# A change to a kernel

A Trainium2 kernel in raw Bass. Each change is traced through the code before it is run; then its result is given, and at the end why.

## The kernel

This version passes the check below. Parts that the changes do not touch are left out, as marked.

~~~python
from contextlib import ExitStack
import concourse.bass as bass
from concourse import mybir
F32 = mybir.dt.float32
BF16 = mybir.dt.bfloat16
U8 = mybir.dt.uint8
ALU = mybir.AluOpType
ACT = mybir.ActivationFunctionType
P = 128
EPS = 1e-5
DT_MIN, DT_MAX = 0.001, 0.1
def mamba_and_binary_mlp_block(nc: bass.Bass, x, norm_w, ffn_w, in_w, conv_w, conv_b, dt_w, dt_b, b_w, c_w,
                               a_log, out_w, gate_w, up_w, down_w, k0, k1, k2, s0, s1, s2, out):
    B, T, D = x.shape
    E = in_w.shape[1] // 2
    N = a_log.shape[0]
    I = gate_w.shape[1]
    H1, H2 = k0.shape[1], k1.shape[1]
    EH = E // P
    IH = I // P
    NJ = T // P
# ... lines 22 to 27 stand in the diff
    TC = 16
    NC = T // TC
    HALF = B // 2
    HQ = Q // 2
    HROW = P // 2
    PROWS = NP * NP * 2
    UROWS = NP * NP * HALF
# ... lines 35 to 38 left out
    STEPS = 2 * TC
    LAG = 3
    TS = 2
    NDEC = 6
# ... lines 43 to 49 left out
    GT = TG // TC
    GTOK = GT * P
    u_stage = nc.dram_tensor("u_stage", (B, NP, T, E), BF16, kind="Internal").ap()
    dt_stage = nc.dram_tensor("dt_stage", (2, T // TS, Q, TS, E), F32, kind="Internal").ap()
    b_stage = nc.dram_tensor("b_stage", (B, NP, NP, T, 2 * N), BF16, kind="Internal").ap()
    with ExitStack() as ctx:
        def sb(name, shape, dt=F32):
            return ctx.enter_context(nc.sbuf_tensor(name, shape, dt))
        def sem(name):
# ... lines 59 to 65 stand in the diff
        w_up = sb("w_up", [P, I])
        w_down = sb("w_down", [P, IH, D])
        nw_col = sb("nw_col", [P, 1])
        fw_col = sb("fw_col", [P, 1])
        cb_col = sb("cb_col", [P, EH])
        a_col = sb("a_col", [P, 3])
        s_col = sb("s_col", [P, 3])
        s_fold = sb("s_fold", [P, 2])
        silu_z = sb("silu_z", [P, EH, B, T])
# ... lines 75 to 91 stand in the diff
            settle(eng)
            for s, v in waits:
# ... lines 94 to 151 stand in the diff
            stats = pb("stats", [P, 2, NJ, 6])
# ... lines 153 to 159 stand in the diff
            u_tok = pb("u_tok", [P, NJ, E])
            u_rest = pb("u_rest", [P, NJ, E])
            b_tok = pb("b_tok", [P, NJ, N])
            b_rest = pb("b_rest", [P, NJ, N])
            u_parts = pb("u_parts", [P, 2, NP, NJ, E], BF16)
            b_parts = pb("b_parts", [P, 2, NP, NJ, 2 * N], BF16)
            names = ("stats_ready moments_ready rms_ready normed_ready normed_t_ready n_feat_ready "
# ... lines 167 to 173 stand in the diff
                def run(q, bb):
                    def at(stage, d):
                        sq, sbb = q + (bb + d) // 2, (bb + d) % 2
# ... lines 177 to 202 stand in the diff
                        sp.dma_start(dt_stage[bb, :, q].rearrange("(p c) s e -> p c (s e)", s=TS, p=P),
                                     dt_tok[:, bb].rearrange("p (c s) e -> p c (s e)", s=TS)
                                     ).then_inc(S[f"dt_stored{bb}"], 16)
                        for parts, stage, i0, i1, ready in (
                                [(u_parts, u_stage[n], 0, 2, "u_mid_ready")]
                                + [(b_parts, b_stage[n, i], 0, NP, "b_split") for i in range(NP)]
                                + [(u_parts, u_stage[n], 2, 3, "u_split")]):
                            wait_all(sp, [(S[ready], n + 1)])
                            sp.dma_start(stage[i0:i1].rearrange("i (p j) e -> p i (j e)", j=NJ),
                                         parts[:, bb, i0:i1].rearrange("p i j e -> p i (j e)")
# ... lines 213 to 227 stand in the diff
                        after(pool, "normed_ready", n, back=1)
                        var = mean_var[:, bb, :, 1]
                        steps = [
                            lambda: nc.gpsimd.tensor_tensor(nrm[:, 0], var, eps_t[:], ALU.add),
                            lambda: nc.gpsimd.tensor_tensor(nrm[:, 1], nrm[:, 0], mhalf[:], ALU.pow),
                            lambda: nc.gpsimd.tensor_tensor(nrm[:, 2], var, nrm[:, 1], ALU.mult),
# ... lines 234 to 240 left out
                        nc.gpsimd.tensor_tensor(nrm[:, 5], nrm[:, 4], nrm[:, 1], ALU.mult).then_inc(S["rms_ready"], 1)
# ... lines 242 to 247 left out
                    def first_rest(q, bb):
# ... lines 249 to 251 left out
                        nc.gpsimd.tensor_tensor(u_rest[:], u_tok[:], u_parts[:, bb, 0], ALU.subtract
                                                ).then_inc(S["u_r1_ready"], 1)
                    def second_rest(q, bb):
                        n = q * 2 + bb
                        after(pool, "u_mid_ready", n)
                        nc.gpsimd.tensor_tensor(u_parts[:, bb, 2], u_rest[:], u_parts[:, bb, 1], ALU.subtract
                                                ).then_inc(S["u_split"], 1)
                    def slot(at):
                        at(norms, 1)
                        at(first_rest, -2)
# ... lines 262 to 298 stand in the diff
                        if isinstance(n, int) and n == 0:
                            pe.wait_ge(weights, NWEIGHTS)
                        after(pe, "xc_ready", n)
                        after(pe, "v_ready", n, back=1)
                        for j in range(NJ):
                            for h in range(EH):
# ... lines 305 to 308 left out
                    def bc_products(q, bb):
                        n = q * 2 + bb
                        after(pe, "u_ready", n, back=1)
                        if isinstance(n, int) and n == 0:
                            pe.wait_ge(S["cb_placed"], 1)
                        for h in range(EH):
# ... lines 315 to 321 stand in the diff
                                ps[:, BT, j * P:(j + 1) * P],
                                cb_feat[:, bb, bass.ds(q, 1), j:T:NJ].rearrange("n o t -> n (o t)"), ident[:])
                        m.then_inc(S["b_proj_ready"], 1)
                        for j in range(NJ):
                            for h in range(EH):
                                m = nc.tensor.transpose(
                                    ps[:, XCT + j // 2, (j % 2) * E + h * P:(j % 2) * E + (h + 1) * P],
                                    xc_feat[:, bb, h, j:T:NJ], ident[:])
                        m.then_inc(S["xc_t_ready"], 1)
                    def slot(at):
                        at(dt_products, -1)
                        at(transpose_normed, 0)
# ... lines 334 to 349 stand in the diff
                        n = q * 2 + bb
                        after(act, "xc_t_ready", n, back=2)
                        for h in range(EH):
                            act.wait_ge(S["xc_proj_ready"], n * EH + h + 1)
# ... lines 354 to 363 stand in the diff
                        nc.scalar.copy(cb_feat[:, bb, bass.ds(q, 1), :].rearrange("p o t -> p (o t)"),
                                       ps[:, CB, :]).then_inc(S["c_ready"], 1)
                    def dt_exp(q, bb):
                        n = q * 2 + bb
                        after(act, "v_ready", n)
                        nc.scalar.activation(soft[:, 0], soft[:, 0], ACT.Exp).then_inc(S["exp_ready"], 1)
                    def dt_log(q, bb):
# ... lines 371 to 378 stand in the diff
                                                        ("b", b_tok, b_parts, "b_copied")):
                            after(act, ready, n)
                            nc.scalar.copy(half(kind, parts, bb, 0), tok[:]).then_inc(S[kind + "_hi_ready"], 1)
                    def half(kind, parts, bb, i):
# ... lines 383 to 388 stand in the diff
                    def slot(at):
                        at(first_parts, -2)
                        at(normed_to_sbuf, 0)
                        at(c_to_sbuf, -1)
                        at(dt_exp, -1)
                        at(second_parts, -2)
# ... lines 395 to 408 stand in the diff
                        after(dve, "stats_ready", n)
                        nc.vector.memset(wait_mark[:], 0.0)
# ... lines 411 to 418 stand in the diff
                        after(dve, "normed_t_ready", n, back=2)
                        for j in range(NJ):
                            m = nc.vector.tensor_scalar(normed[:, bb, j], token_tile(n, j), mean_var[:, bb, j, 0:1],
                                                        nrm[:, 5, j:j + 1], ALU.subtract, ALU.mult)
                        m.then_inc(S["normed_ready"], 1)
                    def dt_bias(q, bb):
                        n = q * 2 + bb
                        after(dve, "tok_proj_ready", n)
                        if isinstance(n, int) and n == 0:
                            dve.wait_ge(weights, NWEIGHTS)
# ... lines 429 to 433 left out
                    def b_to_sbuf(q, bb):
# ... lines 435 to 437 left out
                        nc.vector.tensor_copy(b_tok[:], ps[:, BT, :].rearrange("p (j n) -> p j n", j=NJ)[:, :, 1 - bb:P:2]
                                              ).then_inc(S["b_copied"], 1)
                    def exp_to_p(q, bb):
# ... lines 441 to 443 left out
                        nc.vector.tensor_scalar(soft[:, 1], soft[:, 0], 1.0, None, ALU.min).then_inc(S["w1_step"], 1)
                        dve.wait_ge(S["w1_step"], n + 1)
# ... lines 446 to 465 left out
                    def first_rests(q, bb):
# ... lines 467 to 469 left out
                        nc.vector.tensor_tensor(b_rest[:], b_tok[:], b_parts[:, bb, 0, :, bb:P:2], ALU.subtract
                                                ).then_inc(S["b_r1_ready"], 1)
# ... lines 472 to 486 left out
                    def prepare_scan():
                        dve.wait_ge(const_done, 1)
# ... lines 489 to 510 stand in the diff
            a_ready = sem("a_ready")
            x_in = pb("x_in", [P, GT, D])
            y_tok = pb("y_tok", [P, GT, E])
# ... lines 514 to 522 left out
            base = pb("base", [P, GT, D])
# ... lines 524 to 534 left out
            G = {n: sem(n) for n in names.split()}
# ... lines 536 to 555 left out
            def after(eng, name, g, per=1, back=0):
                if isinstance(g, int) and g - back < 0:
                    return
                eng.wait_ge(G[name], (g - back + 1) * per)
            def columns(ap, part, steps):
                n = ap.shape[-1] // len(steps)
# ... lines 562 to 569 stand in the diff
            self_decayed = [sem(f"self_decayed{p}") for p in range(Q // 2)]
            acc_decayed = sem("acc_decayed")
            self_input = sem("self_input")
            acc_state = sem("acc_state")
            self_state = [sem(f"self_state{p}") for p in range(Q // 2)]
            acc_copied = sem("acc_copied")
            contracted = sem("contracted")
            y_kept = sem("y_kept")
            c_placed = sem("c_placed")
            SELFP, FA, ACCP, YP, FB = 0, 2, 3, 6, 7
# ... lines 580 to 598 left out
            def wait_step(eng, s, t):
                if known(t) and t < 0:
                    return
                eng.wait_ge(s, t + 1)
            with nc.Block() as block:
                @block.sync
                def _(sp):
                    def load_dt(c, slot, waits):
                        wait_all(sp, waits)
                        for bb in range(2):
                            sp.dma_start(decay[bb:P:2, slot].rearrange("n q t e -> n (q t e)"),
# ... lines 610 to 640 stand in the diff
                        for j in range(GT):
                            sp.dma_start(x_in[:, j, :], x[:, bass.ds(g * TG + j * TC, TC), :]
                                         ).then_inc(G["f_x_loaded"], 16)
                    def store(g):
                        wait_all(sp, [(G["f_result"], g + 1)])
# ... lines 646 to 648 left out
                    def body(i, m, last=False):
                        t0 = i * STEPS
                        def next_dt(*done):
                            for k in done:
                                if not (last and k // TS + NDEC - 1 >= BTS):
                                    load_dt(i * BTS + k // TS + NDEC - 1, (m * BTS + k // TS - 1) % NDEC,
# ... lines 655 to 665 stand in the diff
                        next_dt(*range(8, 13, TS))
# ... lines 667 to 677 stand in the diff
                    with sp.Fori(1, (BODIES - 1) // CYCLE) as r:
                        for m in range(CYCLE):
# ... lines 680 to 683 left out
                    sp.wait_ge(G["f_stored"], 16 * GT * NG)
                @block.gpsimd
                def _(pool):
                    def decay_self(i, k, m):
                        t = i * STEPS + k
                        if k % 2 == 0:
                            pool.wait_ge(decay_ready, i * (STEPS // 2) + k // 2 + 1)
                        if known(t) and t == 0:
                            pool.wait_ge(start_zeroed, 1)
                        for p in range(HQ):
                            wait_step(pool, self_state[p], t - 1)
                            nc.gpsimd.tensor_tensor(decayed[:, p], decay[:, dec_slot(m, k), p, k % TS, :],
                                                    state[:, (k - 1) % RING, p * E:(p + 1) * E], ALU.mult
                                                    ).then_inc(self_decayed[p], 1)
                    def finish(g, k):
                        if k == K_RSTD_SUM:
                            after(pool, "f_mv_ready", g)
                            after(pool, "f_xn_ready", g, back=1)
                            nc.gpsimd.tensor_tensor(f_nrm[:, 0], f_mv[:, :, 1], eps_t[:, 0:GT], ALU.add
                                                    ).then_inc(G["f_rstd_sum"], 1)
                        if k == K_RSTD:
                            after(pool, "f_rstd_sum", g)
                            nc.gpsimd.tensor_tensor(f_nrm[:, 1], f_nrm[:, 0], mhalf[:, 0:GT], ALU.pow
                                                    ).then_inc(G["f_rstd_ready"], 1)
                        if k == K_RRMS_SUM:
                            after(pool, "f_sumsq_ready", g)
                            after(pool, "f_n2_ready", g, back=1)
                            nc.gpsimd.tensor_tensor(f_nrm[:, 2], sumsq[:], inv_d[:, 0:GT], ALU.mult
                                                    ).then_inc(G["f_mean_square"], 1)
                            after(pool, "f_mean_square", g)
                            nc.gpsimd.tensor_tensor(f_nrm[:, 2], f_nrm[:, 2], eps_t[:, 0:GT], ALU.add
                                                    ).then_inc(G["f_rrms_sum"], 1)
                        if k == K_RRMS:
                            after(pool, "f_rrms_sum", g)
                            nc.gpsimd.tensor_tensor(f_nrm[:, 3], f_nrm[:, 2], mhalf[:, 0:GT], ALU.pow
                                                    ).then_inc(G["f_rrms_ready"], 1)
                        if k == K_BASE:
                            after(pool, "f_x1_ready", g)
                            after(pool, "f_result", g, back=1)
                            nc.gpsimd.tensor_tensor(base[:], x_in[:], x1[:], ALU.add).then_inc(G["f_base"], 1)
                    def step(i, k, m, r):
                        decay_self(i, k, m)
                        finish_groups(finish, i, k)
                    chunks(pool, step)
                    finish_last(finish)
                @block.tensor
# ... lines 730 to 736 stand in the diff
                        return slice(f * HROW, f * HROW + UROWS)
                    def acc_matmul(m, k, p):
                        cb, kk = (k // TC) % 2, k % TC
                        return nc.tensor.matmul(ps[:, acc_bank(m, k), p * E:(p + 1) * E],
                                                b_rows[rows(1), cb, p, kk, :], moving[rows(1), cb, kk, :],
                                                start=False, stop=False, skip_group_check=True)
                    def self_matmul(k, p):
                        cb, kk = (k // TC) % 2, k % TC
                        return nc.tensor.matmul(ps[:, SELFP + k % 2, p * E:(p + 1) * E], b_rows[rows(0), cb, p, kk, :],
                                                moving[rows(0), cb, kk, :], start=True, stop=True)
                    def wait_chunk(i, k):
                        cb, kk = (k // TC) % 2, k % TC
                        if kk == 0:
                            pe.wait_ge(chunk_loaded[cb], (i + k // STEPS + 1) * (16 * LOADS))
                            pe.wait_ge(b_loaded[cb], (i + k // STEPS + 1) * (16 * Q))
# ... lines 752 to 756 left out
                    def products(i, k, m):
# ... lines 758 to 763 left out
                        for p in range(HQ):
                            acc = acc_matmul(m, k, p)
                            if p == HQ - 1:
                                acc.then_inc(acc_state, 1)
# ... lines 768 to 771 left out
                    def contract(i, k):
# ... lines 773 to 775 left out
                        cb, kk = (k // TC) % 2, k % TC
# ... lines 777 to 886 left out
                def _(act):
                    act.wait_ge(weights, NWEIGHTS)
                    nc.scalar.activation(a_col[:, 1:2], a_col[:, 0:1], ACT.Exp).then_inc(a_exp, 1)
                    act.wait_ge(a_exp, 1)
                    nc.scalar.mul(a_col[:, 2:3], a_col[:, 1:2], -1.0).then_inc(a_ready, 1)
                    act.wait_ge(a_ready, 1)
                    def exp_decay(i, k, m, r):
# ... lines 894 to 899 left out
                        pair = decay[:, slot, :, ts:ts + 2, :].rearrange("p q t e -> p q (t e)")
                        nc.scalar.activation(pair, pair, ACT.Exp, scale=a_col[:, 2:3]).then_inc(decay_ready, 1)
# ... lines 902 to 907 left out
                    def copy_state(i, k, m):
# ... lines 909 to 911 left out
                        act.wait_ge(acc_state, t + 2)
# ... lines 913 to 961 left out
                def _(dve):
                    nc.vector.memset(state[:, RING - 1, 0:SELF], 0.0).then_inc(start_zeroed, 1)
                    def step(i, k, m, r):
                        t = i * STEPS + k
                        if k % 2 == 0:
                            dve.wait_ge(decay_ready, i * (STEPS // 2) + k // 2 + 1)
                        dve.wait_ge(acc_state, t + 1)
# ... lines 969 to 986 left out
                    def binary_weights(k):
                        if k == 10:
                            dve.wait_ge(weights, NWEIGHTS)
                            nc.vector.tensor_scalar(s_fold[:], s_col[:, 1:3], 2.0, None, ALU.mult).then_inc(bin_step, 1)
                        if k == 12:
                            dve.wait_ge(bin_loaded, 16 * 3)
                            nc.vector.tensor_tensor(w0[:], k0_raw[:, 0, :], k0_raw[:, 1, :], ALU.subtract).then_inc(bin_step, 1)
                        if k == 14:
                            nc.vector.tensor_scalar(w2[:], k2_raw[:], 2.0, -1.0, ALU.mult, ALU.add).then_inc(bin_step, 1)
                        if k == 16:
                            dve.wait_ge(bin_step, 3)
                            nc.vector.tensor_scalar(w0[:], w0[:], 2.0, None, ALU.mult).then_inc(bin_ready, 1)
                        if k == 18:
                            nc.vector.tensor_scalar(w2[:], w2[:], s_fold[:, 1:2], None, ALU.mult).then_inc(bin_ready, 1)
                        if k == 20:
                            nc.vector.tensor_scalar(w1[:], k1_raw[:], 2.0, -1.0, ALU.mult, ALU.add).then_inc(bin_ready, 1)
                    def keep_y(chunk, g, cb):
                        dve.wait_ge(contracted, (chunk + 1) * TC)
                        after(dve, "f_y_t_ready", g, back=1)
                        nc.vector.tensor_copy(y_tok[:, cb], ps[:, YP, 0:E]).then_inc(y_kept, 1)
                    def finish(g, k):
# ... lines 1008 to 1062 left out
                        if k == K_HID:
# ... lines 1064 to 1066 left out
                            nc.vector.scalar_tensor_tensor(gate[:].rearrange("p h t -> p (h t)"),
                                                           gate[:].rearrange("p h t -> p (h t)"), 0.5, ps[:, FA, :],
                                                           ALU.mult, ALU.mult).then_inc(G["f_hid_ready"], 1)
# ... lines 1070 to 1120 left out
~~~

## The check

Each version is built for the chip and then run in the instruction-level simulator with its race detector on. The run must end, and the outputs must be finite and agree with the reference within bounds. A version can fail by a data race, a semaphore race, a deadlock, NaN or inf, wrong values, a read of memory that it has not written, or a refusal by the build. The simulator fills memory that was never written with NaN and refuses most reads of bytes that still belong to an earlier tile.

## Change 1, to the kernel above

~~~diff
--- before.py
+++ after.py
@@ -22,6 +22,7 @@
     NP = 3
     Q = B // 2
     TAPS = conv_w.shape[0]
+    XB = B // 2
     PAD_L = (TAPS - 1) // 2
     TPAD = T + TAPS - 1
     assert D == P and 2 * N == P and T % P == 0
@@ -59,7 +60,7 @@
             return ctx.enter_context(nc.semaphore(name))
         ps = ctx.enter_context(nc.psum_tensor("ps", [P, 8, 512], F32))
         ident = sb("ident", [P, P])
-        zero_w = sb("zero_w", [P, P])
+        zero_b = sb("zero_b", [P, E], BF16)
         mhalf = sb("mhalf", [P, NJ])
         w_out = sb("w_out", [P, EH, D])
         w_gate = sb("w_gate", [P, I])
@@ -75,17 +76,26 @@
         cb_feat = sb("cb_feat", [P, 2, Q, T])
         b_rows = sb("b_rows", [P, 2, HQ, TC, P], BF16)
         c_cols = sb("c_cols", [P, 2, Q, TC * 2 * TC])
+        moving = sb("moving", [P, 2, TC, E], BF16)
+        k0_raw = sb("k0_raw", [P, 2, H1], U8)
+        k1_raw = sb("k1_raw", [P, H1 // P, H2], U8)
+        k2_raw = sb("k2_raw", [P, H2 // P, D], U8)
         wait_mark = sb("wait_mark", [P, 1])
+        table_mark = sb("table_mark", [P, 1])
         inv_d = sb("inv_d", [P, NJ])
         eps_t = sb("eps_t", [P, NJ])
         parity = sb("parity", [P, 2])
         first_weights = sem("first_weights")
         weights = sem("weights")
+        bin_loaded = sem("bin_loaded")
+        chunk_loaded = [sem("chunk_loaded0"), sem("chunk_loaded1")]
+        b_loaded = [sem("b_loaded0"), sem("b_loaded1")]
+        rows_zeroed = sem("rows_zeroed")
+        const_set = sem("const_set")
         const_zero = sem("const_zero")
         const_done = sem("const_done")
         taps_ready = sem("taps_ready")
-        x_first_loaded = sem("x_first_loaded")
-        x_rest_loaded = sem("x_rest_loaded")
+        x_loaded = [sem(f"x_loaded{k}") for k in range(B // 2)]
         def settle(eng):
             eng.wait_ge(weights, NWEIGHTS)
         def wait_all(eng, waits):
@@ -94,58 +104,50 @@
                 if not (isinstance(v, int) and v <= 0):
                     eng.wait_ge(s, v)
         c1 = ctx.enter_context(ExitStack())
-        x_tok = c1.enter_context(nc.sbuf_tensor("x_tok", [P, B, NJ, D], F32))
+        x_tok = c1.enter_context(nc.sbuf_tensor("x_tok", [P, XB, NJ, D], F32))
         w_in = c1.enter_context(nc.sbuf_tensor("w_in", [P, 2 * E], F32))
         w_tap = c1.enter_context(nc.sbuf_tensor("w_tap", [P, TAPS, E], F32))
         w_dt = c1.enter_context(nc.sbuf_tensor("w_dt", [P, EH, E], F32))
         cb_raw = c1.enter_context(nc.sbuf_tensor("cb_raw", [P, EH, 2, N], F32))
         w_cb = c1.enter_context(nc.sbuf_tensor("w_cb", [P, EH, 2, P], F32))
         dtb_bc = c1.enter_context(nc.sbuf_tensor("dtb_bc", [P, E], F32))
-        with ExitStack() as c0:
-            conv_bc = c0.enter_context(nc.sbuf_tensor("conv_bc", [P, TAPS, E], F32))
-            with nc.Block() as block:
-                first_loads = [
-                    (w_in[:], in_w),
-                    (conv_bc[:], conv_w.rearrange("k o e -> o k e").partition_broadcast(P).rearrange("p o k e -> p (o k) e")),
-                    (nw_col[:], norm_w.unsqueeze(1)),
-                ] + [(cb_col[:, h:h + 1], conv_b[h * P:(h + 1) * P].unsqueeze(1)) for h in range(EH)]
-                loads = [
-                    (w_dt[:], dt_w.rearrange("(h p) e -> p h e", p=P)),
-                    (cb_raw[:, :, 0], c_w.rearrange("(h p) n -> p h n", p=P)),
-                    (cb_raw[:, :, 1], b_w.rearrange("(h p) n -> p h n", p=P)),
-                    (dtb_bc[:], dt_b.partition_broadcast(P)),
-                    (w_out[:], out_w.rearrange("(h p) d -> p h d", p=P)),
-                    (w_gate[:], gate_w), (w_up[:], up_w), (w_down[:], down_w.rearrange("(h p) d -> p h d", p=P)),
-                    (fw_col[:], ffn_w.unsqueeze(1)),
-                    (a_col[0:P:2, 0:1], a_log.unsqueeze(1)), (a_col[1:P:2, 0:1], a_log.unsqueeze(1)),
-                    (s_col[:, 0:1], s0.partition_broadcast(P)), (s_col[:, 1:2], s1.partition_broadcast(P)),
-                    (s_col[:, 2:3], s2.partition_broadcast(P)),
-                ]
-                NFIRST = 16 * len(first_loads)
-                NWEIGHTS = 16 * len(loads)
-                tokens_in = x.rearrange("b (p j) d -> p b (j d)", j=NJ)
-                x_rows = x_tok[:].rearrange("p b j d -> p b (j d)")
-                @block.sync
-                def _(sp):
-                    sp.dma_start(x_rows[:, 0:2], tokens_in[:, 0:2]).then_inc(x_first_loaded, 16)
-                    for dst, src in first_loads:
-                        sp.dma_start(dst, src, allow_slow_non_contiguous=True).then_inc(first_weights, 16)
-                @block.gpsimd
-                def _(pool):
-                    nc.gpsimd.memset(ident[:], 0.0).then_inc(const_zero, 1)
-                    nc.gpsimd.memset(zero_w[:], 0.0)
-                    nc.gpsimd.memset(mhalf[:], -0.5)
-                    nc.gpsimd.memset(eps_t[:], EPS)
-                    nc.gpsimd.memset(inv_d[:], 1.0 / D)
-                    pool.wait_ge(const_zero, 1)
-                    nc.gpsimd.affine_select(out=ident[:], in_=ident[:], compare_op=ALU.not_equal, fill=1.0, base=0,
-                                            pattern=[[-1, P]], channel_multiplier=1).then_inc(const_done, 1)
-                @block.vector
-                def _(dve):
-                    dve.wait_ge(first_weights, NFIRST)
-                    for k in range(TAPS):
-                        tap = nc.vector.tensor_tensor(w_tap[:, k, :], w_in[:, 0:E], conv_bc[:, k, :], ALU.mult)
-                    tap.then_inc(taps_ready, 1)
+        conv_bc = c1.enter_context(nc.sbuf_tensor("conv_bc", [P, TAPS, E], F32))
+        first_loads = [
+            (w_in[:], in_w),
+            (conv_bc[:], conv_w.rearrange("k o e -> o k e").partition_broadcast(P).rearrange("p o k e -> p (o k) e")),
+            (nw_col[:], norm_w.unsqueeze(1)),
+        ] + [(cb_col[:, h:h + 1], conv_b[h * P:(h + 1) * P].unsqueeze(1)) for h in range(EH)]
+        loads = [
+            (w_dt[:], dt_w.rearrange("(h p) e -> p h e", p=P)),
+            (cb_raw[:, :, 0], c_w.rearrange("(h p) n -> p h n", p=P)),
+            (cb_raw[:, :, 1], b_w.rearrange("(h p) n -> p h n", p=P)),
+            (dtb_bc[:], dt_b.partition_broadcast(P)),
+            (w_out[:], out_w.rearrange("(h p) d -> p h d", p=P)),
+            (w_gate[:], gate_w), (w_up[:], up_w), (w_down[:], down_w.rearrange("(h p) d -> p h d", p=P)),
+            (fw_col[:], ffn_w.unsqueeze(1)),
+            (a_col[0:P:2, 0:1], a_log.unsqueeze(1)), (a_col[1:P:2, 0:1], a_log.unsqueeze(1)),
+            (s_col[:, 0:1], s0.partition_broadcast(P)), (s_col[:, 1:2], s1.partition_broadcast(P)),
+            (s_col[:, 2:3], s2.partition_broadcast(P)),
+        ]
+        NFIRST = 16 * len(first_loads)
+        NWEIGHTS = 16 * len(loads)
+        tokens_in = x.rearrange("b (p j) d -> p b (j d)", j=NJ)
+        x_rows = x_tok[:].rearrange("p b j d -> p b (j d)")
+        def load_u(sp, t, cb):
+            for f in range(2):
+                r0 = f * HROW
+                sp.dma_start(moving[r0:r0 + UROWS, cb].rearrange("r t e -> r (t e)"),
+                             u_stage[f * HALF:(f + 1) * HALF, :, bass.ds(t, TC), :]
+                             .rearrange("b i t e -> (b i) (t e)")
+                             .unsqueeze(1).broadcast_to([HALF * NP, NP, TC * E])
+                             ).then_inc(chunk_loaded[cb], 16)
+        def load_b(sp, t, cb, pairs):
+            for pair in pairs:
+                r0 = (pair // HQ) * HROW + (pair % HQ) * PROWS
+                sp.dma_start(b_rows[r0:r0 + PROWS, cb, pair % HQ].rearrange("r t n -> r (t n)"),
+                             b_stage[2 * pair:2 * pair + 2, :, :, bass.ds(t, TC), :]
+                             .rearrange("b i j t n -> (b i j) (t n)")
+                             ).then_inc(b_loaded[cb], 16)
         with c1:
             def pb(name, shape, dt=F32):
                 return c1.enter_context(nc.sbuf_tensor(name, shape, dt))
@@ -153,7 +155,7 @@
             mean_var = pb("mean_var", [P, 2, NJ, 2])
             nrm = pb("nrm", [P, 6, NJ])
             normed = pb("normed", [P, 2, NJ, D])
-            n_feat = pb("n_feat", [P, 2, TPAD])
+            n_feat = pb("n_feat", [P, B, TPAD])
             xc_feat = pb("xc_feat", [P, 2, EH, T])
             soft = pb("soft", [P, 3, NJ, E])
             dt_tok = pb("dt_tok", [P, 2, NJ, E])
@@ -167,7 +169,7 @@
                      "xc_proj_ready z_proj_ready xc_ready z_ready tok_proj_ready xc_t_ready b_proj_ready c_proj_ready c_ready "
                      "v_ready exp_ready p_ready ln_ready log_err_ready dt0_ready dt_ready u_ready "
                      "b_copied u_split b_split parts_stored0 parts_stored1 dt_stored0 dt_stored1 pads_ready nrm_step "
-                     "cb_placed u_hi_ready b_hi_ready u_r1_ready b_r1_ready u_mid_ready b_mid_ready w1_step")
+                     "b_zeroed cb_placed u_hi_ready b_hi_ready u_r1_ready b_r1_ready u_mid_ready b_mid_ready w1_step")
             S = {n: sem(n) for n in names.split()}
             STORES = 2 + NP
             def batches(eng, slot, filling=None):
@@ -177,26 +179,27 @@
                         if not isinstance(q, int) or 0 <= sq * 2 + sbb < B:
                             stage(sq, sbb)
                     slot(at)
-                for s in range(-1, 4):
+                for s in range(-1, B + 2):
                     run(s // 2, s % 2)
                     if s == 0 and filling is not None:
                         filling()
-                with eng.Fori(2, Q - 1) as q:
-                    for bb in range(2):
-                        run(q, bb)
-                for s in range(B - 2, B + 2):
-                    run(s // 2, s % 2)
             def after(eng, name, n, per=1, back=0):
                 if isinstance(n, int) and n - back < 0:
                     return
                 eng.wait_ge(S[name], (n - back + 1) * per)
             NRM, BT, XC, DTT, CB, XCT = 0, 1, 2, 4, 6, 6
+            ZB = (XC, NRM)
             with nc.Block() as block:
                 @block.sync
                 def _(sp):
+                    sp.dma_start(x_rows[:, 0:2], tokens_in[:, 0:2]).then_inc(x_loaded[0], 16)
+                    for dst, src in first_loads:
+                        sp.dma_start(dst, src, allow_slow_non_contiguous=True).then_inc(first_weights, 16)
                     for dst, src in loads:
                         sp.dma_start(dst, src, allow_slow_non_contiguous=True).then_inc(weights, 16)
-                    sp.dma_start(x_rows[:, 2:B], tokens_in[:, 2:B]).then_inc(x_rest_loaded, 16)
+                    sp.dma_start(x_rows[:, 2:XB], tokens_in[:, 2:XB]).then_inc(x_loaded[1], 16)
+                    for dst, src in ((k0_raw, k0), (k1_raw, k1), (k2_raw, k2)):
+                        sp.dma_start(dst[:], src.rearrange("(h p) f -> p h f", p=P)).then_inc(bin_loaded, 16)
                     def store(q, bb):
                         n = q * 2 + bb
                         wait_all(sp, [(S["dt_ready"], n + 1)])
@@ -213,15 +216,33 @@
                                          ).then_inc(S[f"parts_stored{bb}"], 16)
                     for q in range(Q):
                         for bb in range(2):
+                            n = q * 2 + bb
+                            if n < B - XB and n % 2 == 0:
+                                sp.wait_ge(S["normed_ready"], n + 2)
+                                sp.dma_start(x_rows[:, n:n + 2], tokens_in[:, XB + n:XB + n + 2]
+                                             ).then_inc(x_loaded[(XB + n) // 2], 16)
                             store(q, bb)
+                    sp.wait_ge(rows_zeroed, 2)
                     for bb in range(2):
                         sp.wait_ge(S[f"parts_stored{bb}"], Q * (16 * STORES))
+                    for cb in range(2):
+                        load_u(sp, cb * TC, cb)
+                        load_b(sp, cb * TC, cb, range(Q))
+                    for bb in range(2):
                         sp.wait_ge(S[f"dt_stored{bb}"], Q * 16)
                 @block.gpsimd
                 def _(pool):
+                    nc.gpsimd.memset(ident[:], 0.0).then_inc(const_zero, 1)
+                    nc.gpsimd.memset(mhalf[:], -0.5)
+                    nc.gpsimd.memset(inv_d[:], 1.0 / D)
+                    nc.gpsimd.memset(eps_t[:], EPS).then_inc(const_set, 1)
+                    pool.wait_ge(const_zero, 1)
+                    nc.gpsimd.affine_select(out=ident[:], in_=ident[:], compare_op=ALU.not_equal, fill=1.0, base=0,
+                                            pattern=[[-1, P]], channel_multiplier=1).then_inc(const_done, 1)
+                    nc.gpsimd.memset(zero_b[:], 0.0)
                     nc.gpsimd.memset(n_feat[:, :, 0:PAD_L], 0.0)
-                    nc.gpsimd.memset(n_feat[:, :, PAD_L + T:TPAD], 0.0)
-                    nc.gpsimd.memset(b_parts[:], 0.0).then_inc(S["pads_ready"], 1)
+                    nc.gpsimd.memset(n_feat[:, :, PAD_L + T:TPAD], 0.0).then_inc(S["pads_ready"], 1)
+                    pool.wait_ge(const_set, 1)
                     def norms(q, bb):
                         n = q * 2 + bb
                         after(pool, "moments_ready", n)
@@ -262,37 +283,46 @@
                         at(log_err, -1)
                         at(second_rest, -2)
                     def prepare_scan():
+                        nc.gpsimd.memset(b_parts[:], 0.0).then_inc(S["b_zeroed"], 1)
                         pool.wait_ge(weights, NWEIGHTS)
                         for bb in range(2):
                             for kind in range(2):
                                 m = nc.gpsimd.tensor_copy(w_cb[:, :, bb, (bb + kind) % 2:P:2], cb_raw[:, :, kind])
                         m.then_inc(S["cb_placed"], 1)
-                        nc.gpsimd.memset(b_rows[:, 0], 0.0)
+                        nc.gpsimd.memset(b_rows[:, 0], 0.0).then_inc(rows_zeroed, 1)
                     batches(pool, slot, prepare_scan)
                 @block.tensor
                 def _(pe):
                     pe.wait_ge(const_done, 1)
-                    pe.wait_ge(taps_ready, 1)
                     def transpose_normed(q, bb):
                         n = q * 2 + bb
                         after(pe, "normed_ready", n)
-                        after(pe, "z_ready", n, back=1)
+                        after(pe, "n_feat_ready", n, back=1)
                         for j in range(NJ):
                             m = nc.tensor.transpose(ps[:, NRM, j * P:(j + 1) * P], normed[:, bb, j], ident[:])
                         m.then_inc(S["normed_t_ready"], 1)
                     def project(q, bb):
                         n = q * 2 + bb
+                        if isinstance(n, int) and n == 0:
+                            pe.wait_ge(taps_ready, 1)
                         after(pe, "n_feat_ready", n)
                         after(pe, "xc_ready", n, back=1)
                         for h in range(EH):
                             for k in range(TAPS):
                                 m = nc.tensor.matmul(ps[:, XC + h, :], w_tap[:, k, h * P:(h + 1) * P],
-                                                     n_feat[:, bb, k:k + T], start=(k == 0), stop=(k == TAPS - 1))
+                                                     n_feat[:, bass.ds(n, 1), k:k + T].rearrange("d o t -> d (o t)"),
+                                                     start=(k == 0), stop=(k == TAPS - 1))
                             m.then_inc(S["xc_proj_ready"], 1)
-                        after(pe, "b_copied", n, back=1)
+                    def project_z(n):
+                        if n == 0:
+                            pe.wait_ge(S["xc_ready"], B)
+                        if n == 1:
+                            pe.wait_ge(S["b_copied"], B)
+                        if n >= 2:
+                            pe.wait_ge(S["z_ready"], n - 1)
                         for h in range(EH):
-                            m = nc.tensor.matmul(ps[:, NRM + h, :], w_in[:, E + h * P:E + (h + 1) * P],
-                                                 n_feat[:, bb, PAD_L:PAD_L + T], start=True, stop=True)
+                            m = nc.tensor.matmul(ps[:, ZB[n % 2] + h, :], w_in[:, E + h * P:E + (h + 1) * P],
+                                                 n_feat[:, n, PAD_L:PAD_L + T], start=True, stop=True)
                         m.then_inc(S["z_proj_ready"], 1)
                     def dt_products(q, bb):
                         n = q * 2 + bb
@@ -315,7 +345,7 @@
                             m = nc.tensor.matmul(ps[:, CB, :], w_cb[:, h, bb, :], xc_feat[:, bb, h, :],
                                                  start=(h == 0), stop=(h == EH - 1))
                         m.then_inc(S["c_proj_ready"], 1)
-                        after(pe, "z_ready", n)
+                        after(pe, "b_copied", n, back=1)
                         after(pe, "c_ready", n)
                         for j in range(NJ):
                             m = nc.tensor.transpose(
@@ -334,16 +364,19 @@
                         at(bc_products, -1)
                         at(project, 0)
                     batches(pe, slot)
+                    for n in range(B):
+                        project_z(n)
                 @block.scalar
                 def _(act):
+                    act.wait_ge(const_set, 1)
+                    nc.scalar.activation(table_mark[:], eps_t[:, 0:1], ACT.Silu)
                     act.wait_ge(first_weights, NFIRST)
                     act.wait_ge(S["pads_ready"], 1)
                     def normed_to_sbuf(q, bb):
                         n = q * 2 + bb
                         after(act, "normed_t_ready", n)
-                        after(act, "z_proj_ready", n, back=2)
                         nc.scalar.activation(
-                            n_feat[:, bb, PAD_L:PAD_L + T].rearrange("d (p j) -> d p j", j=NJ),
+                            n_feat[:, bass.ds(n, 1), PAD_L:PAD_L + T].rearrange("d o (p j) -> d (o p) j", j=NJ),
                             ps[:, NRM, :].rearrange("d (j p) -> d p j", j=NJ), ACT.Copy, scale=nw_col[:, 0:1]
                         ).then_inc(S["n_feat_ready"], 1)
                     def silus(q, bb):
@@ -354,10 +387,10 @@
                             m = nc.scalar.activation(xc_feat[:, bb, h, :], ps[:, XC + h, :], ACT.Silu,
                                                      bias=cb_col[:, h:h + 1])
                         m.then_inc(S["xc_ready"], 1)
-                        after(act, "z_proj_ready", n)
-                        m = nc.scalar.activation(silu_z[:, :, bass.ds(n, 1), :].rearrange("p h o t -> p h (o t)"),
-                                                 ps[:, NRM:NRM + EH, :], ACT.Silu)
-                        m.then_inc(S["z_ready"], 1)
+                    def silu_of_z(n):
+                        act.wait_ge(S["z_proj_ready"], n + 1)
+                        nc.scalar.activation(silu_z[:, :, n, :], ps[:, ZB[n % 2]:ZB[n % 2] + EH, :], ACT.Silu
+                                             ).then_inc(S["z_ready"], 1)
                     def c_to_sbuf(q, bb):
                         n = q * 2 + bb
                         after(act, "c_proj_ready", n)
@@ -371,8 +404,13 @@
                         n = q * 2 + bb
                         after(act, "p_ready", n)
                         nc.scalar.activation(soft[:, 0], soft[:, 1], ACT.Ln, bias=1.0).then_inc(S["ln_ready"], 1)
+                        if isinstance(n, int) and n == B - 1:
+                            for z in range(2):
+                                silu_of_z(z)
                     def first_parts(q, bb):
                         n = q * 2 + bb
+                        if isinstance(n, int) and n == 0:
+                            act.wait_ge(S["b_zeroed"], 1)
                         if not (isinstance(q, int) and q == 0):
                             act.wait_ge(S[f"parts_stored{bb}"], q * (16 * STORES))
                         for kind, tok, parts, ready in (("u", u_tok, u_parts, "u_ready"),
@@ -383,6 +421,8 @@
                         return parts[:, bb, i, :, bb:P:2] if kind == "b" else parts[:, bb, i]
                     def second_parts(q, bb):
                         n = q * 2 + bb
+                        if isinstance(n, int) and n == B - 1:
+                            silu_of_z(2)
                         for kind, rest, parts in (("u", u_rest, u_parts), ("b", b_rest, b_parts)):
                             after(act, kind + "_r1_ready", n)
                             nc.scalar.copy(half(kind, parts, bb, 1), rest[:]).then_inc(S[kind + "_mid_ready"], 1)
@@ -395,14 +435,13 @@
                         at(dt_log, -1)
                         at(silus, 0)
                     batches(act, slot)
+                    for z in range(3, B):
+                        silu_of_z(z)
                 @block.vector
                 def _(dve):
                     def moments(q, bb):
                         n = q * 2 + bb
-                        if not isinstance(n, int) or n < 2:
-                            dve.wait_ge(x_first_loaded, 16)
-                        if not isinstance(n, int) or n >= 2:
-                            dve.wait_ge(x_rest_loaded, 16)
+                        dve.wait_ge(x_loaded[n // 2], 16)
                         for j in range(NJ):
                             m = nc.vector.bn_stats(stats[:, bb, j], token_tile(n, j))
                         m.then_inc(S["stats_ready"], 1)
@@ -411,8 +450,13 @@
                         for j in range(NJ):
                             m = nc.vector.bn_aggr(mean_var[:, bb, j], stats[:, bb, j])
                         m.then_inc(S["moments_ready"], 1)
+                        if isinstance(n, int) and n == 0:
+                            dve.wait_ge(first_weights, NFIRST)
+                            for k in range(TAPS):
+                                tap = nc.vector.tensor_tensor(w_tap[:, k, :], w_in[:, 0:E], conv_bc[:, k, :], ALU.mult)
+                            tap.then_inc(taps_ready, 1)
                     def token_tile(n, j):
-                        return x_tok[:, bass.ds(n, 1), j].rearrange("p o d -> p (o d)")
+                        return x_tok[:, n % XB, j]
                     def normalize(q, bb):
                         n = q * 2 + bb
                         after(dve, "rms_ready", n)
@@ -489,22 +533,17 @@
                         for bb in range(2):
                             nc.vector.tensor_reduce(parity[:, bb:bb + 1], ident[:, bb:P:2], mybir.AxisListType.X, ALU.add)
                         nc.vector.memset(c_cols[:], 0.0)
-                        nc.vector.memset(b_rows[:, 1], 0.0)
+                        nc.vector.memset(b_rows[:, 1], 0.0).then_inc(rows_zeroed, 1)
                     batches(dve, slot, prepare_scan)
         with ExitStack() as c2:
             def pb(name, shape, dt=F32):
                 return c2.enter_context(nc.sbuf_tensor(name, shape, dt))
-            moving = pb("moving", [P, 2, TC, E], BF16)
             decay = pb("decay", [P, NDEC, Q, TS, E])
             state = pb("state", [P, RING, QE])
             decayed = pb("decayed", [P, Q // 2, E])
-            k0_raw = pb("k0_raw", [P, 2, H1], U8)
-            k1_raw = pb("k1_raw", [P, H1 // P, H2], U8)
-            k2_raw = pb("k2_raw", [P, H2 // P, D], U8)
             w0 = pb("w0", [P, H1])
             w1 = pb("w1", [P, H1 // P, H2])
             w2 = pb("w2", [P, H2 // P, D])
-            bin_loaded = sem("bin_loaded")
             bin_step = sem("bin_step")
             bin_ready = sem("bin_ready")
             a_exp = sem("a_exp")
@@ -562,8 +601,6 @@
                 return ap[:, part * n:(part + 1) * n]
             def share(items, part, parts):
                 return items[part * len(items) // parts:(part + 1) * len(items) // parts]
-            chunk_loaded = [sem("chunk_loaded0"), sem("chunk_loaded1")]
-            b_loaded = [sem("b_loaded0"), sem("b_loaded1")]
             start_zeroed = sem("start_zeroed")
             dt_loaded = [sem(f"dt_loaded{j}") for j in range(NDEC)]
             decay_ready = sem("decay_ready")
@@ -610,31 +647,8 @@
                                          dt_stage[bb, bass.ds(c, 1)].rearrange("c q t e -> c (q t e)")
                                          .broadcast_to([N, Q * TS * E])
                                          ).then_inc(dt_loaded[slot], 16)
-                    def load_u(t, cb, waits):
-                        wait_all(sp, waits)
-                        for f in range(2):
-                            r0 = f * HROW
-                            sp.dma_start(moving[r0:r0 + UROWS, cb].rearrange("r t e -> r (t e)"),
-                                         u_stage[f * HALF:(f + 1) * HALF, :, bass.ds(t, TC), :]
-                                         .rearrange("b i t e -> (b i) (t e)")
-                                         .unsqueeze(1).broadcast_to([HALF * NP, NP, TC * E])
-                                         ).then_inc(chunk_loaded[cb], 16)
-                    def load_b(t, cb, pairs):
-                        for pair in pairs:
-                            r0 = (pair // HQ) * HROW + (pair % HQ) * PROWS
-                            sp.dma_start(b_rows[r0:r0 + PROWS, cb, pair % HQ].rearrange("r t n -> r (t n)"),
-                                         b_stage[2 * pair:2 * pair + 2, :, :, bass.ds(t, TC), :]
-                                         .rearrange("b i j t n -> (b i j) (t n)")
-                                         ).then_inc(b_loaded[cb], 16)
-                    load_dt(0, 0, [])
-                    load_u(0, 0, [])
-                    load_b(0, 0, range(Q))
-                    for c in range(1, NDEC):
+                    for c in range(NDEC):
                         load_dt(c, c, [])
-                    load_u(TC, 1, [])
-                    load_b(TC, 1, range(Q))
-                    for dst, src in ((k0_raw, k0), (k1_raw, k1), (k2_raw, k2)):
-                        sp.dma_start(dst[:], src.rearrange("(h p) f -> p h f", p=P)).then_inc(bin_loaded, 16)
                     def load_tokens(g):
                         if not (known(g) and g == 0):
                             wait_all(sp, [(G["f_base"], g)])
@@ -655,11 +669,12 @@
                                             [(self_state[1], t0 + k)])
                         first = known(i) and i == 0
                         if not first:
-                            load_u(t0 + TC, 1, [(acc_state, t0 + 1)])
-                            load_b(t0 + TC, 1, range(0, 2))
+                            wait_all(sp, [(acc_state, t0 + 1)])
+                            load_u(sp, t0 + TC, 1)
+                            load_b(sp, t0 + TC, 1, range(0, 2))
                         next_dt(*range(TS, 5, TS))
                         if not first:
-                            load_b(t0 + TC, 1, range(2, Q))
+                            load_b(sp, t0 + TC, 1, range(2, Q))
                         next_dt(*([6] if TS == 2 else []))
                         if not (known(i) and i < 2):
                             store(i - 2)
@@ -667,11 +682,12 @@
                         load_tokens(i)
                         next_dt(*range(12 + TS, 17, TS))
                         if not last:
-                            load_u(t0 + STEPS, 0, [(acc_state, t0 + TC + 1)])
-                            load_b(t0 + STEPS, 0, range(0, 2))
+                            wait_all(sp, [(acc_state, t0 + TC + 1)])
+                            load_u(sp, t0 + STEPS, 0)
+                            load_b(sp, t0 + STEPS, 0, range(0, 2))
                         next_dt(*range(16 + TS, 21, TS))
                         if not last:
-                            load_b(t0 + STEPS, 0, range(2, Q))
+                            load_b(sp, t0 + STEPS, 0, range(2, Q))
                         next_dt(*range(20 + TS, STEPS + 1, TS))
                     for i in range(3):
                         body(i, i)
@@ -730,7 +746,7 @@
                 def _(pe):
                     for f in range(NACC):
                         for h in range(2):
-                            m = nc.tensor.matmul(ps[:, ACCP + f, h * E:(h + 1) * E], zero_w[:, :], w_gate[:, 0:E],
+                            m = nc.tensor.matmul(ps[:, ACCP + f, h * E:(h + 1) * E], zero_b[:, 0:P], zero_b[:, 0:E],
                                                  start=(h == 0), stop=(h == 1), skip_group_check=True)
                     m.then_inc(acc_state, 1)
                     def rows(f):
~~~

### Trace

1. Inventory.
 - Constants: `XB = B // 2`. `zero_w` F32 [P,P] becomes `zero_b` BF16 [P,E].
 - SBUF: `moving` and the three raw U8 tiles move to the outer scope. `table_mark` is new, `x_tok` halves, `conv_bc` joins `c1`, and `n_feat` goes from 2 to B slots.
 - Semaphores: `bin_loaded`, `chunk_loaded` and `b_loaded` move outward. `rows_zeroed`, `const_set`, `b_zeroed` and the list `x_loaded` are new.
 - The first Block is merged into the second. `batches` is fully unrolled.
 - Sync refills `x_tok` and loads the first two chunks of `moving` and `b_rows`.
 - Tensor: z products move to the end, on banks `ZB = (XC, NRM)`; several waits change.
 - Scalar: Silu table preload, and z silus at the end.
 - Vector: taps are built inside `moments(0)`.
 - Scan block: loads are removed or moved, and the accumulator zeroing uses `zero_b`.

2. Sizes. One `x_in` tile is B*TC rows on 128 partitions with TC=16, so B=8, Q=4, HQ=2, XB=4. A full-bank `ps[:, CB, :]` with T columns gives T=512, NJ=4. `XCT + j // 2` with two E-wide halves gives E=256, EH=2. One body per token group gives GT=2 and, from the full-bank `gate` product, I=256.

3. Does phase one still fit? The width of H1, H2 and TAPS is not printed; take 512, 512 and 4.
 - Outer: `ident`, `zero_b` and the weights 5120; `silu_z` 32768; `cb_feat`, `b_rows`, `c_cols`, `moving` 4 × 16384 = 65536; raw tiles 1024+2048+512 = 3584; small tiles about 350. That is 107358 B.
 - `c1` up to `conv_bc`: 8192+2048+4096+2048+1024+2048+1024+4096 = 24576.
 - Remaining `c1`: 352 + `normed` 4096 + `n_feat` 8*515*4 = 16480 + `xc_feat` 8192 + `soft` 12288 + `dt_tok` 8192 + u tiles 8192 + b tiles 2048 + `u_parts` 12288 + `b_parts` 6144 = 78272.
 - Total 210206 B, against about 208 KiB. It fits by about 2,600 B on these assumed widths; hidden small tiles or wider H would matter, so some risk remains. The scan phase only has its tiles relocated.

4. Refill of `x_tok`. Loads: batches 0,1 on `x_loaded[0]`; rows 2:4 on `x_loaded[1]`. At n=0 Sync waits `normed_ready` ≥ 2, then overwrites slots 0:2 with batches 4,5 on `x_loaded[2]`. At n=2 it waits ≥ 4 and loads 6,7 on `x_loaded[3]`. `moments(n)` waits `x_loaded[n // 2]` and `token_tile` uses n % 4. Statistics reads precede normalization of the same batch, so `normed_ready` covers both reads. Each semaphore receives exactly one DMA, so 16 means landed.

5. Can that refill deadlock? Sync reaches the n=2 refill after `store(0,1)`, which needs `u_split` ≥ 2. `at(second_rest, -2)` gives it in slot 3. The Vector stage order is left out, but `moments(6)` cannot precede slot 4 unless it looks ahead more than two; Pool's matching `norms` looks ahead one. `moments(4)` needs only batch 1 normalized. `dt_tok` reuse by batch 2 needs `store(0,0)`, which sits behind `normed_ready` ≥ 2 only. No cycle is visible.

6. Unrolling. Slots -1..9 replace -1..3, the loop, and 6..9. For s=-1, q=-1 and bb=1; `at(norms, 1)` yields batch 0. Slot 9 with -2 yields batch 7. The bounds test covers the rest, and n is now always a Python int, as `x_loaded[n // 2]` needs.

7. Removed Block barrier: who now guards the constants and taps? `ident` has `const_zero` then `const_done`, awaited by Tensor and by Vector's `prepare_scan`. `mhalf`, `inv_d` and `eps_t` are memset before `const_set`; Pool waits for it before `norms`, and each Q7 core serves its own partitions in order. Scalar also waits `const_set` before reading `eps_t`. The taps: Vector waits `first_weights`, writes `w_tap`, raises `taps_ready`; `project(0)` waits it. The later read of `w_in` by `project_z` is ordered through the same wait. `nw_col` and `cb_col` are behind Scalar's `first_weights` wait.

8. `n_feat`. Pads for all eight slots are set before `pads_ready`, which Scalar awaits; Tensor inherits it by `n_feat_ready`. The dropped `z_proj_ready` back=2 protected slot reuse, and no slot is reused now.

9. `b_parts` zeroing now comes after Pool's slot 0. The first writer is `first_parts(0)` in slot 2, which waits `b_zeroed` ≥ 1. Later b parts follow through `b_hi_ready`, so nothing gets wiped.

10. PSUM waits. Bank 0 is written by `transpose_normed(n)` after `n_feat_ready` ≥ n, meaning batch n-1 was read out. Bank 1 used to hold half of z; now only b transposes write it during the pipeline, and `after(pe, "b_copied", n, back=1)` covers the Vector read. Banks 2,3 keep `xc_ready` back=1.

11. The z tail. z0 goes to banks 2,3 after `xc_ready` ≥ 8. z1 goes to banks 0,1 after `b_copied` ≥ 8; the last bank 0 read was already awaited by `project(7)`. z2 waits `z_ready` ≥ 1, z3 waits ≥ 2, and z7 waits ≥ 6, each the silu of the bank pair being rewritten. Scalar waits `z_proj_ready` ≥ n+1. Both are in order, z0 to z7.

12. Could Scalar's early z0, z1 in `dt_log(7)` block their own supply? Tensor needs `c_ready` of batch 7 first, which comes from `c_to_sbuf` earlier in slot 8. z1 needs Vector's copy of b7, whose input is issued by Tensor in slot 8. Scalar outputs Vector might need before it (`b_hi_ready`, `b_mid_ready` for 6, `exp_ready` for 7, `ln_ready` for 7) all precede `silu_of_z(0)`. Vector's hidden slot order cannot create a visible cycle. z2 in `second_parts(7)` needs only `z_ready` = 1.

13. Early chunk loads. Sync waits `rows_zeroed` ≥ 2 (one from Pool for `b_rows[:, 0]`, one from Vector for half 1), then both `parts_stored` at 4*16*5 = 320; `store` issues 1+3+1 = 5 DMAs on `parts_stored`. The DRAM data has landed before it is read. These loads may remain in flight past the Block, but their targets are outer tiles, and Tensor waits `chunk_loaded` and `b_loaded` in `wait_chunk`. `dt_stored` is awaited before `load_dt`. In the scan body the same `acc_state` values still precede `load_u`.

14. Accumulator zeroing: both operands are BF16, 128 and 256 columns, output FP32 in PSUM, legal. h=0 starts and clears the bank's bits; h=1 finds bits clear and overwrites its columns. By the Trainium skill's PSUM page all 512 columns then have their bits set on all four quadrants, so `start=False` products add onto zero. `zero_b` was memset in the previous Block.

15. Weighing. No unordered pair or cycle was found. The riskiest new access is the refill over live `x_tok` slots, closed by `sp.wait_ge(S["normed_ready"], n + 2)`; next come the z banks, closed by `z_ready`. The residual doubt is SBUF space with unprinted widths and the hidden Vector slot order. The forecast is that the version will pass.

Verdict before the run: it passes the check (chance of passing: 83 in 100).

### Result

The version passed the check. It also gave the right result on a Trainium2 chip.

## Why change 1 passed

A near version failed with a semaphore race:

~~~text
SemaphoreRace: SP (I-77) increments semaphore 113:x_rest_loaded from 16 to 32 and is not ordered after DVE (I-1052)'s wait for it >= 16, which can be met by SP (I-72) (incremented it to 16) and also by this update: on hardware the wait may pass after either.
~~~

From that version to this one:

~~~diff
--- before.py
+++ after.py
@@ -96,6 +96,5 @@
         const_done = sem("const_done")
         taps_ready = sem("taps_ready")
-        x_first_loaded = sem("x_first_loaded")
-        x_rest_loaded = sem("x_rest_loaded")
+        x_loaded = [sem(f"x_loaded{k}") for k in range(B // 2)]
         def settle(eng):
             eng.wait_ge(weights, NWEIGHTS)
@@ -194,10 +193,10 @@
                 @block.sync
                 def _(sp):
-                    sp.dma_start(x_rows[:, 0:2], tokens_in[:, 0:2]).then_inc(x_first_loaded, 16)
+                    sp.dma_start(x_rows[:, 0:2], tokens_in[:, 0:2]).then_inc(x_loaded[0], 16)
                     for dst, src in first_loads:
                         sp.dma_start(dst, src, allow_slow_non_contiguous=True).then_inc(first_weights, 16)
                     for dst, src in loads:
                         sp.dma_start(dst, src, allow_slow_non_contiguous=True).then_inc(weights, 16)
-                    sp.dma_start(x_rows[:, 2:XB], tokens_in[:, 2:XB]).then_inc(x_rest_loaded, 16)
+                    sp.dma_start(x_rows[:, 2:XB], tokens_in[:, 2:XB]).then_inc(x_loaded[1], 16)
                     for dst, src in ((k0_raw, k0), (k1_raw, k1), (k2_raw, k2)):
                         sp.dma_start(dst[:], src.rearrange("(h p) f -> p h f", p=P)).then_inc(bin_loaded, 16)
@@ -222,5 +221,5 @@
                                 sp.wait_ge(S["normed_ready"], n + 2)
                                 sp.dma_start(x_rows[:, n:n + 2], tokens_in[:, XB + n:XB + n + 2]
-                                             ).then_inc(x_rest_loaded, 16)
+                                             ).then_inc(x_loaded[(XB + n) // 2], 16)
                             store(q, bb)
                     sp.wait_ge(rows_zeroed, 2)
@@ -443,8 +442,5 @@
                     def moments(q, bb):
                         n = q * 2 + bb
-                        if n < 2:
-                            dve.wait_ge(x_first_loaded, 16)
-                        else:
-                            dve.wait_ge(x_rest_loaded, n // 2 * 16)
+                        dve.wait_ge(x_loaded[n // 2], 16)
                         for j in range(NJ):
                             m = nc.vector.bn_stats(stats[:, bb, j], token_tile(n, j))
~~~

The likeliest break is the refill of the halved `x_tok`. Sync waits only `sp.wait_ge(S["normed_ready"], n + 2)` before loading batches 4 and 5. That protects slots 0 and 1 from being overwritten too early, but says nothing about Vector's wait for batches 2 and 3.

In the near version the load of rows `2:XB` and both refills raised `x_rest_loaded`, while `moments` waited `n // 2 * 16`: 16 for n=2,3, 32 for n=4,5, 48 for n=6,7. The first refill could raise 16 to 32 before Vector passed its wait for 16. The message states that pair: I-77 increments, and I-1052 waits. I-1052 is likely the wait of batch 2 or 3.

Here each batch pair has a semaphore with one DMA: `x_loaded[0]` and `x_loaded[1]` for the first loads, and `x_loaded[(XB + n) // 2]`, which is index 2 or 3, for the refills. `dve.wait_ge(x_loaded[n // 2], 16)` can then be met by that DMA alone.

The rule comes from the message: a wait must not be meetable by a later increment that is ordered after neither the wait nor the increments it counts. The Trainium skill's DMA page gives the hazard: DMAs in flight sharing a semaphore can fill the count before the earlier data has landed. The starting kernel had one DMA on `x_rest_loaded`. The passing version also gave the right result on the chip.

The trace in hindsight. Step 4 decided it: "Each semaphore receives exactly one DMA, so 16 means landed." The last step names the refill but credits only the `normed_ready` wait; that line guards the overwrite, not the count.

Step 5 is false in "which sits behind `normed_ready` ≥ 2 only": `store(0,0)` also waits `dt_ready` ≥ 1.

The space total recounts to 210206 B, about 2,600 B under the limit, but rests on assumed TAPS, H1 and H2. Steps 5 and 12 rest on Vector's left-out stage order, and step 2 infers its shapes. The pass settles that this build fits and that the run ends; it does not confirm the assumed widths.

To carry over. When a one-time load becomes a load plus refills, check both that the refill waits for the old data's readers and that its increment cannot meet a consumer's earlier wait. A semaphore per load closes the second point.
